# A change to a kernel

A Trainium2 kernel in raw Bass. Each change is traced through the code before it is run; then its result is given, and at the end why.

## The inputs

From the reference program:

~~~python
kernel_name = 'mk_early_fusion_embed_d2_tok_img768_r4_6aa579'
~~~

The reference program's inputs, by name, type and shape:

~~~text
x: float32 [4, 3, 64, 64]
x_txt: int32 [4, 77]
mask_BS_i0_1: int32 [4, 77]
L0_tok_W0: float32 [64, 48]
L0_tok_b0: float32 [64]
L0_tok_W1: float32 [64, 192]
L0_tok_b1: float32 [64]
L0_tok_W2: float32 [64, 768]
L0_tok_b2: float32 [64]
L0_tok_Wf: float32 [192, 192]
L0_tok_bf: float32 [192]
L0_tok_idx0: int32 [4096]
L0_tok_idx1: int32 [1024]
L0_tok_idx2: int32 [256]
L0_txt_word_emb: float32 [30522, 192]
L0_txt_pos_emb3: float32 [3, 192]
L0_txt_type_emb: float32 [2, 192]
L0_txt_emb_ln_g: float32 [192]
L0_txt_emb_ln_b: float32 [192]
L0_txt_Wq: float32 [2, 192, 192]
L0_txt_bq: float32 [2, 192]
L0_txt_Wk: float32 [2, 192, 192]
L0_txt_bk: float32 [2, 192]
L0_txt_Wv: float32 [2, 192, 192]
L0_txt_bv: float32 [2, 192]
L0_txt_Wo: float32 [2, 192, 192]
L0_txt_bo: float32 [2, 192]
L0_txt_ln1_g: float32 [2, 192]
L0_txt_ln1_b: float32 [2, 192]
L0_txt_W1: float32 [2, 192, 768]
L0_txt_b1: float32 [2, 768]
L0_txt_W2: float32 [2, 768, 192]
L0_txt_b2: float32 [2, 192]
L0_txt_ln2_g: float32 [2, 192]
L0_txt_ln2_b: float32 [2, 192]
L0_txt_Wg: float32 [192, 192]
L0_txt_bg: float32 [192]
L0_txt_pos_emb2: float32 [128, 192]
L0_txt_type_emb2: float32 [2, 192]
L0_txt_norm_g: float32 [192]
L0_txt_norm_b: float32 [192]
L0_attn_Wq: float32 [192, 192]
L0_attn_bq: float32 [192]
L0_attn_Wk: float32 [192, 192]
L0_attn_bk: float32 [192]
L0_attn_Wv: float32 [192, 192]
L0_attn_bv: float32 [192]
L0_attn_Wo: float32 [192, 192]
L0_attn_bo: float32 [192]
L0_ffn_gate_weight: float32 [16, 192]
L0_ffn_Wg: float32 [16, 768, 192]
L0_ffn_Wu: float32 [16, 768, 192]
L0_ffn_Wd: float32 [16, 192, 768]
L0_ffn_Ws_g: float32 [384, 192]
L0_ffn_Ws_u: float32 [384, 192]
L0_ffn_Ws_d: float32 [192, 384]
L1_attn_mu: float32 [12, 192]
L1_attn_val_w: float32 [192, 192]
L1_attn_val_b: float32 [192]
L1_attn_w1: float32 [192, 768]
L1_attn_b1: float32 [768]
L1_attn_w2: float32 [768, 192]
L1_attn_b2: float32 [192]
L1_attn_ln_g: float32 [192]
L1_attn_ln_b: float32 [192]
L1_ffn_Wg: float32 [192, 8]
L1_ffn_W1: float32 [8, 192, 768]
L1_ffn_b1: float32 [8, 768]
L1_ffn_W2: float32 [8, 768, 192]
L1_ffn_b2: float32 [8, 192]
~~~

## The kernel

This version passes the check below. Parts that the changes do not touch are left out, as marked.

~~~python
from contextlib import ExitStack, contextmanager
import concourse.bass as bass
from concourse import mybir
ALU = mybir.AluOpType
ACT = mybir.ActivationFunctionType
AX = mybir.AxisListType
F32 = mybir.dt.float32
I32 = mybir.dt.int32
U32 = mybir.dt.uint32
I8 = mybir.dt.int8
BF16 = mybir.dt.bfloat16
B = 4
# ... lines 13 to 23 left out
ST = SEQ // RT
# ... lines 25 to 49 left out
assert NSB % 2 == 0
# ... lines 51 to 93 left out
def layer_norm(m, name, src, dst, nblk, blk, eps, gamma=None, beta=None, background=None,
# ... lines 95 to 99 left out
    assert tile * tiles == blk
# ... lines 101 to 691 left out
HC = HEADS * HPAD // 128
# ... lines 693 to 857 left out
                s_dn, s_rd, s_sp, s_no, s_pj, s_ad):
            with nc.Block() as block:
                @block.tensor
                def _(pe):
                    for j in range(NBLK):
                        for ch in range(HC):
                            last = nc.tensor.matmul(ps[0:HEADS, j, 0:BLK], w["den"][:, ch, :],
                                                    cx[:, ch, j * BLK:(j + 1) * BLK], start=ch == 0, stop=ch == HC - 1)
                        last.then_inc(s_dn, 1)
                    def spread(j):
                        pe.wait_ge(s_rd, j + 1)
                        for ch in range(HC):
                            if j:
                                pe.wait_ge(s_no, HC * (j - 1) + ch + 1)
                            nc.tensor.matmul(ps[:, 3 + ch, 0:BLK], w["spread"][:, ch * 128:(ch + 1) * 128],
                                             rden[:, j, :], start=True, stop=True).then_inc(s_sp, 1)
                    spread(0)
                    for j in range(NBLK):
                        if j + 1 < NBLK:
                            spread(j + 1)
                        pe.wait_ge(s_no, HC * (j + 1))
                        for c in range(C):
                            if j:
                                pe.wait_ge(s_ad, C * (j - 1) + c + 1)
                            for k in range(HC):
                                last = nc.tensor.matmul(ps[0:Q, 6 + c, 0:BLK], w["o"][:, k, c * Q:(c + 1) * Q],
                                                        cx[:, k, j * BLK:(j + 1) * BLK],
                                                        start=k == 0, stop=k == HC - 1)
                            last.then_inc(s_pj, 1)
                @block.vector
                def _(dve):
                    def recip(j):
                        dve.wait_ge(s_dn, j + 1)
                        nc.vector.reciprocal(rden[:, j, :], ps[0:HEADS, j, 0:BLK]).then_inc(s_rd, 1)
                    def add(j):
                        cols = slice(j * BLK, (j + 1) * BLK)
                        for c in range(C):
                            dve.wait_ge(s_pj, C * j + c + 1)
                            nc.vector.scalar_tensor_tensor(m.h[:, c, cols], ps[0:Q, 6 + c, 0:BLK], w["bo"][:, c:c + 1],
                                                           m.h[:, c, cols], ALU.add, ALU.add).then_inc(s_ad, 1)
                    recip(0)
                    recip(1)
                    for j in range(NBLK):
                        for ch in range(HC):
                            dve.wait_ge(s_sp, HC * j + ch + 1)
                            part = cx[:, ch, j * BLK:(j + 1) * BLK]
                            nc.vector.tensor_tensor(part, part, ps[:, 3 + ch, 0:BLK], ALU.mult).then_inc(s_no, 1)
                        if j + 2 < NBLK:
                            recip(j + 2)
                        if j:
                            add(j - 1)
                    add(NBLK - 1)
def attention0_step(m, w, bufs, front, weigh):
    nc, ps = m.nc, m.ps
    qs, ks, negm, mdiff, mparts, negmt, ve, p, parts, vals, cx = bufs
    pf = p[:, :, :, :, :].bitcast(F32)
    stacked = (qs, ks)
    FRONT_BANKS = 3
    CTX = 7
    stacks = [[("s", 4 * ch + h, i) for h in range(4) for i in range(2)] for ch in range(HC)]
    maxima = [[("m", ch, t, j) for t in range(ST) for j in range(4)] for ch in range(HC)]
    units = list(stacks[0])
    for ch in range(1, HC):
        for k in range(4):
            mx, st = maxima[ch - 1][3 * k:3 * k + 3], stacks[ch][2 * k:2 * k + 2]
            units += [mx[0], mx[1], st[0], mx[2], st[1]]
    units += maxima[HC - 1]
    owner, nth, done = [], [], {"act": 0, "dve": 0}
    for f, u in enumerate(units):
        who = "act" if u[0] == "s" and (f % 3 or weigh is None and f % 2) else "dve"
        owner.append(who)
        done[who] += 1
        nth.append(done[who])
    emptied_by = lambda who, wanted: max([nth[f] for f, u in enumerate(units) if owner[f] == who and wanted(u)],
                                         default=0)
    weights = []
    for ch in range(HC):
        below = [("b", ch, i) for i in range(2 * ST)]
        weights += below[:2] + ([("w", ch - 1)] if ch else []) + below[2:]
    weights.append(("w", HC - 1))
# ... lines 938 to 944 stand in the diff
        order.insert(len(order) - 1 if weigh else len(order), ("t",))
    with signals(nc, "a0", "front", "emptied_act", "emptied_dve", "mchain", "negT", "vals", "below", "weights", "ctx",
                 "ctx_read") as (s_f, s_fa, s_fd, s_mc, s_nt, s_vl, s_bl, s_p, s_pv, s_cr):
        s_empty = {"act": s_fa, "dve": s_fd}
        index = {u: f for f, u in enumerate(units)}
        if front:
            fcols = bass.ds(front[0] * SEQ, SEQ)
            fq = front[1]
        if weigh:
            wcols = bass.ds(weigh[0] * SEQ, SEQ)
            wq = weigh[1]
        def empty_stack(copy, u):
            _, h, i = u
            f = index[u]
            copy(stacked[i][:, fq, h, :], ps[0:STACK, f % FRONT_BANKS, 0:SEQ]).then_inc(s_empty[owner[f]], 1)
        with nc.Block() as block:
            @block.tensor
            def _(pe):
                def free_bank(f):
                    if f >= FRONT_BANKS:
                        g = f - FRONT_BANKS
                        pe.wait_ge(s_empty[owner[g]], nth[g])
                for u in order:
                    if u[0] == "s":
                        _, h, i = u
                        c, hh = divmod(h, HQ)
                        free_bank(index[u])
                        for k in range(PARTS):
                            o = (hh * PARTS + k) * STACK
                            last = nc.tensor.matmul(ps[0:STACK, index[u] % FRONT_BANKS, 0:SEQ],
                                                    w["stack"][:, i, o:o + STACK], parts[:, i, k, c, fcols],
                                                    start=k == 0, stop=k == PARTS - 1)
                        last.then_inc(s_f, 1)
                    elif u[0] == "m":
                        _, ch, t, j = u
                        h = 4 * ch + j
                        free_bank(index[u])
                        if t == 0:
                            for who in ("act", "dve"):
                                pe.wait_ge(s_empty[who], emptied_by(who, lambda v, h=h: v[:2] == ("s", h)) or 1)
                        nc.tensor.matmul(ps[0:RT, index[u] % FRONT_BANKS, 0:SEQ], qs[:, fq, h, t * RT:(t + 1) * RT],
                                         ks[:, fq, h, :], start=True, stop=True).then_inc(s_f, 1)
                    elif u[0] == "b":
                        _, ch, i = u
                        t, pair = divmod(i, 2)
                        v = ch * 2 * ST + i
                        if v >= 2:
                            pe.wait_ge(s_p, v - 1)
                        for j in range(2):
                            h = 4 * ch + 2 * pair + j
                            out = ps[0:RT, 3 + 2 * (v % 2) + j, 0:SEQ]
                            nc.tensor.matmul(out, ks[:, wq, h, t * RT:(t + 1) * RT], qs[:, wq, h, :],
                                             start=True, stop=False)
                            last = nc.tensor.matmul(out, w["pick"][:, h, :], negmt[:, wq, :],
                                                    start=False, stop=True)
                        last.then_inc(s_bl, 1)
                    elif u[0] == "w":
                        ch = u[1]
                        pe.wait_ge(s_p, 2 * ST * (ch + 1))
                        if ch == 0:
                            pe.wait_ge(s_vl, 1)
                        else:
                            pe.wait_ge(s_cr, ch)
                        for t in range(ST):
                            for j in range(4):
                                last = nc.tensor.matmul(ps[HPAD * j:HPAD * (j + 1), CTX, 0:SEQ],
                                                        ve[:, t, 4 * ch + j, :], pf[:, ch % 2, t, j, :],
                                                        start=t == 0, stop=t == ST - 1)
                        last.then_inc(s_pv, 1)
                    else:
                        pe.wait_ge(s_mc, 4)
                        for t in range(ST):
                            last = nc.tensor.matmul(ps[0:PARTS * HEADS, 0, t * RT:(t + 1) * RT],
                                                    mparts[:, t, :, :].rearrange("p k h -> p (k h)"),
                                                    w["ident"][:, :], start=True, stop=True)
                        last.then_inc(s_nt, 1)
            @block.scalar
            def _(act):
                for u in order:
                    if u == ("b", 0, 3):
                        nc.scalar.copy(ve[:, :, :, 0:DH], vals[:, bass.ds(weigh[0] * ST, ST), :]
                                       .rearrange("p t (h d) -> p t h d", d=DH)).then_inc(s_vl, 1)
                    if u[0] == "s" and owner[index[u]] == "act":
                        act.wait_ge(s_f, index[u] + 1)
# ... lines 1029 to 1043 left out
            def _(dve):
                for u in order:
                    if u[0] == "s" and owner[index[u]] == "dve":
                        dve.wait_ge(s_f, index[u] + 1)
                        empty_stack(nc.vector.tensor_copy, u)
                    elif u[0] == "m":
                        _, ch, t, j = u
                        dve.wait_ge(s_f, index[u] + 1)
                        nc.vector.tensor_reduce(negm[:, t, 4 * ch + j:4 * ch + j + 1],
                                                ps[0:RT, index[u] % FRONT_BANKS, 0:SEQ], AX.X, ALU.max,
                                                negate=True).then_inc(s_fd, 1)
                        if u == units[-1]:
# ... lines 1056 to 1063 left out
def pick_tokens(m, x_rows, y_rows, ids, vals, wgu, wd, gw, first_weights):
    nc, ps = m.nc, m.ps
    with ExitStack() as ctx:
# ... lines 1067 to 1080 left out
        with signals(nc, "pk", "loaded", "score", "sig", "turned", "rows", "zero", "stored", "gu", "silu", "up", "hid",
                     "down", "downc", "round", "order", "best", "topf") as (
# ... lines 1083 to 1721 left out
def run_blocks(m, xs, xr, slots, ys, owner):
# ... lines 1723 to 1725 left out
    assert TURNS * AHEAD == NSB
# ... lines 1727 to 2058 left out
~~~

## The check

Each version is built for the chip and then run in the instruction-level simulator with its race detector on. The run must end, and the outputs must be finite and agree with the reference within bounds. A version can fail by a data race, a semaphore race, a deadlock, NaN or inf, wrong values, a read of memory that it has not written, or a refusal by the build. The simulator fills memory that was never written with NaN and refuses most reads of bytes that still belong to an earlier tile. The race detector takes semaphore waits and drains, with what follows from them, as order. Queue order serves between TensorE's matmuls and transposes, except in the row-tile case below; on another engine it does not order a compute instruction's write after an earlier compute instruction's read, whatever the distance. It also counts as data races, when nothing orders them, two engines on one PSUM bank and 32-partition quadrant, reads included; two matmuls from different row tiles of one tiling mode into one bank and quadrant; and two Pool instructions in which different Q7 cores both read or both write the same 16 partitions, the cores being counted from each operand's start partition. A wait on an engine's compute instruction covers its earlier compute instructions. Most reads of SBUF or PSUM bytes last written under another tensor's name are refused, padding included.

## Change 1, to the kernel above

~~~diff
--- before.py
+++ after.py
@@ -938,7 +938,7 @@
     order = []
     f_list, w_list = (list(units) if front else []), (list(weights) if weigh else [])
     while f_list or w_list:
-        n = 5 if len(f_list) > len(maxima[-1]) else 3
+        n = 3 if len(f_list) > len(maxima[-1]) else 2
         order += f_list[:n] + w_list[:1]
         f_list, w_list = f_list[n:], w_list[1:]
     if front:
~~~

### Trace

1. The only hunk changes the interleave of `order`. `n` goes from 5 to 3 while `len(f_list) > len(maxima[-1])`, and from 3 to 2 afterwards. No shape, bank index or semaphore name changes. What moves is the relative place of front units (banks 0..2, `s_f`, `s_fa`, `s_fd`), weight units (banks 3..7, `s_bl`, `s_p`, `s_vl`, `s_pv`, `s_cr`) and the one `("t",)` unit (bank 0, `s_mc`, `s_nt`).

2. Sizes of the lists. `stacks[ch]` has 4*2 = 8 entries and `maxima[ch]` has 4*ST. The build of `units` takes `maxima[ch - 1][3 * k:3 * k + 3]` for k = 0..3 and uses all three, so 4*ST = 12 and ST = 3. Front units total 20*HC. Each ch of `weights` has 2*ST = 6 "b" entries plus one "w", 7*HC in all. HC itself is on a line whose constants are left out. The projection block uses banks `3 + ch` and `6 + c`, which points to HC = 3, with 60 front and 21 weight entries. Smaller values are checked too.

3. Old interleave, HC = 3, `front` and `weigh` both set. 60 falls by 5 for ten trips to 10 (15 is still above 12), then 10, 7, 4, 1, 0 in four trips. Front runs out in 14 trips and the weights last 21. The tail of `order` is weight entries, the last being `("w", 2)`.

4. New interleave, HC = 3. First trip: 60 to 57, one weight taken. Middle: after 16 trips the list holds 12. That is not above 12, so n = 2 from there: 12, 10, 8, 6, 4, 2, 0 takes six trips. The total is 22 trips against 21 weights. Trip 21 takes front units 56 and 57 and the last weight `("w", 2)`. Trip 22 appends front units 58 and 59 alone. `order` therefore ends `..., u56, u57, ("w", 2), u58, u59`.

5. Does another HC escape this? HC = 2: 40 falls by 3 for ten trips to 10, then five trips, 15 against 14 weights. HC = 1: 20, 17, 14, 11 in three trips, then six, 9 against 7. Front outlasts the weights in each case, so the doubt over HC changes nothing.

6. Where does "t" land? `order.insert(len(order) - 1 if weigh else len(order), ("t",))` puts it before the last entry when `weigh` is set. Formerly that entry was the last "w". Now it is u59, which is `units[-1]` = ("m", 2, 2, 3). The tail becomes `u58, ("t",), u59`.

7. TensorE at "t" runs `pe.wait_ge(s_mc, 4)` before its matmuls. VectorE's chain sits under `if u == units[-1]:`. Its body is left out, but that guarded place follows `dve.wait_ge(s_f, index[u] + 1)`, which is `s_f` >= 60. TensorE has made 59 increments (u0..u58) when it meets "t"; the 60th comes from u59, behind "t" in the same stream. Could `s_mc` reach 4 without the last maximum? The printed structure places the `mchain` work under the last-unit guard, and the chain needs the complete `negm`. TensorE waits for VectorE and VectorE waits for TensorE.

8. Is anything met earlier? `free_bank(f)` waits for unit f-3, whose emptying stands earlier in every engine's `order`. The t == 0 maxima wait for stacks of the same h, also earlier in `units`. A "w" waits for `s_p` >= 6*(ch+1), with its "b" entries ahead of it. The ScalarE copy of `vals` stays at ("b", 0, 3), before ("w", 0). Relative order inside each list is kept, and the banks of the two lists are disjoint, so these waits still close.

9. Calls with only one of the two. Front alone puts "t" at the very end, after u59, and is sound. Weigh alone inserts no "t". The call sites are left out, but the function takes `front` and `weigh` as separate arguments and the interleave only matters when both are given, so a combined call is expected for four samples.

10. Weighing: in the first call with both arguments, TensorE stops at `s_mc` >= 4 while VectorE stops at `s_f` >= 60. This is certain on every schedule, and no race or space fault was found ahead of it. The forecast is a deadlock.

Verdict before the run: it deadlocks (chance of passing: 3 in 100).

### Result

The version deadlocked.

~~~text
DeadlockException: Deadlock detected!
simulate(): machine quiescent with 19 timeline(s) still parked — deadlock:
  core 0 I-2600: parked on SemWait { wait: SyncWait { sync_type: semaphore, id: 217, ant_name: Some("a0_mchain"), wait_mode: sem_ge_imm, wait_value: Some(4), wait_reg: None }, receive_overhead_ns: 29 }
  core 0 I-2676: parked on SemWait { wait: SyncWait { sync_type: semaphore, id: 218, ant_name: Some("a0_negT"), wait_mode: sem_ge_imm, wait_value: Some(1), wait_reg: None }, receive_overhead_ns: 8 }
  core 0 I-2774: parked on SemWait { wait: SyncWait { sync_type: semaphore, id: 214, ant_name: Some("a0_front"), wait_mode: sem_ge_imm, wait_value: Some(60), wait_reg: None }, receive_overhead_ns: 7 }
[cut]
~~~

## Trying a fix

Steps 6 and 7 found this. The parked waits are `a0_mchain` at 4 and `a0_front` at 60; `a0_negT` at 1 follows from the first. The printed part is cut after these. The repair tried here puts `("t",)` behind `units[-1]` whichever list ends last.

~~~diff
--- before.py
+++ after.py
@@ -943,5 +943,5 @@
         f_list, w_list = f_list[n:], w_list[1:]
     if front:
-        order.insert(len(order) - 1 if weigh else len(order), ("t",))
+        order.insert(max(len(order) - 1, order.index(units[-1]) + 1), ("t",))
     with signals(nc, "a0", "front", "emptied_act", "emptied_dve", "mchain", "negT", "vals", "below", "weights", "ctx",
                  "ctx_read") as (s_f, s_fa, s_fd, s_mc, s_nt, s_vl, s_bl, s_p, s_pv, s_cr):
~~~

With HC = 3 the combined call now ends `u58, u59, ("t",)`, so TensorE issues the 60th `s_f` increment before it waits for `s_mc`. Front alone keeps its place at the end. Bank 0 was last used by u57, which VectorE has read before the chain ends. The remaining risk is a left-out ScalarE or VectorE branch that relies on a weight unit following "t"; none is visible, and all engines likely walk the same `order`. Chance of passing: 91 in 100.

The patched version passed the check.

The run confirms that the combined call now ends and its outputs agree; the patched version was not run on a chip. The patch cures the fault and keeps the new interleave whole. In the combined call `("w", 2)` already preceded "t" after change 1; the patch only moves "t" from before u59 to behind it. The forecast's remark on branches after "t" rested on left-out lines. The printed code shows no other place to mend.

## Why change 1 failed

The rule comes from the code and the message: a wait must not stand, in its own engine's stream, ahead of the instruction whose increment it depends on through another engine. Before the change, front ran out in 14 trips against 21 for the weights, so the last entry was a weight entry and "t" followed every front unit. The Trainium skill's page on debugging hangs names unsatisfiable semaphore waits as a cause, so a chip would hang too (not run).

The trace in hindsight. The forecast of the trace was right, by the true cause. Steps 4, 6 and 7 decided it, and they hold.

Step 7 rested on left-out lines for the claim that the `mchain` increments follow the last maximum; the parked waits and the passing run of the patched version, which moved only "t", support it. Step 2 inferred HC = 3, which the wait for 60 confirms. Step 9 guessed that a call with both `front` and `weigh` exists; the deadlock fits only such a call. Step 8 spoke for ScalarE's stream, partly left out; the passing run contradicts none of it.

To carry over. When the ratio that interleaves two instruction lists changes, count the trips of each list and see which one ends last, then check that any entry inserted by position from the tail still follows the entry whose result it waits for.
